# A change to a kernel

A Trainium2 kernel in Tile for eight cores. Each change is traced through the code before it is run; then its result is given, and at the end why.

## The inputs

From the reference program:

~~~python
kernel_name = 'mk_recurrent_d1_jaxref_r8_56355d'
~~~

The reference program's inputs, by name, type and shape, before any split over the cores:

~~~text
L0_attn_x: bfloat16 [4, 1024, 256]
L0_attn_w_q: bfloat16 [256, 256]
L0_attn_w_k: bfloat16 [256, 64]
L0_attn_w_v: bfloat16 [256, 64]
L0_attn_w_o: bfloat16 [256, 256]
L0_attn_attn_norm_w: bfloat16 [256]
L0_attn_moe_norm_w: bfloat16 [256]
L0_attn_gate_w: bfloat16 [256, 8]
L0_attn_w1: bfloat16 [8, 256, 128]
L0_attn_w3: bfloat16 [8, 256, 128]
L0_attn_w2: bfloat16 [8, 128, 256]
L0_ffn_gate_w: bfloat16 [704, 256]
L0_ffn_up_w: bfloat16 [704, 256]
L0_ffn_down_w: bfloat16 [256, 704]
L0_ffn_gate_s: bfloat16 [704]
L0_ffn_up_s: bfloat16 [704]
L0_ffn_down_s: bfloat16 [256]
~~~

## The kernel

This version passes the check below. Lines that stand in the diff are not repeated here, as marked.

~~~python
import numpy as np
import concourse.bass as bass
import concourse.tile as tile
from concourse import mybir
from concourse.masks import make_identity
F32 = mybir.dt.float32
BF = mybir.dt.bfloat16
FP = mybir.dt.float16
FR = mybir.dt.float32r
AF = mybir.ActivationFunctionType
ALU = mybir.AluOpType
AX = mybir.AxisListType
ET = mybir.EngineType
# ... lines 14 to 26 stand in the diff
        c, s = np.cos(ang.astype(np.float64)) * scale, np.sin(ang.astype(np.float64)) * scale
        cc = np.repeat(c, 2, axis=-1)
        ss = np.stack([-s, s], axis=-1).reshape(cc.shape)
# ... lines 30 to 53 stand in the diff
        tc.psum_pool(name="pss", bufs=2) as pss,
# ... lines 55 to 218 stand in the diff
            V.tensor_tensor(q1[:], pq[:].rearrange("p (h f) -> p h f", h=16), qc.unsqueeze(1).to_broadcast([128, 16, 16]), ALU.mult)
            qv = pq[:].rearrange("p (h f t) -> p h f t", h=16, t=2)
# ... lines 221 to 265 stand in the diff
            for b in range(nb):
                last = b == nb - 1
                lo = 64 if last else 0
# ... lines 269 to 282 stand in the diff
                        for r in range(4):
                            PE.matmul(O[lo:128, 4 * g + r, :], pt[:, gg, r * w:(r + 1) * w], Va[:, b, g, :],
                                      start=first, stop=last, skip_group_check=True)
                            first = False
            rz = wk.tile([128, 16], F32, name="rz")
# ... lines 288 to 293 stand in the diff
            aoT = wk.tile([128, 2, 128], FP, name="aoT")
            V.tensor_copy(aoT[:], pat[:])
            po = psm.tile([128, 256], F32, name="po", tag="m")
            for c in range(2):
                PE.matmul(po[:], aoT[:, c], wo[:, c], start=c == 0, stop=c == 1)
            s1 = wk.tile([128, 256], F32, name="s1")
            V.tensor_tensor(s1[:], po[:], xno[:, j], ALU.add)
            sq = wk.tile([128, 256], BF, name="sq")
            ss = wk.tile([128, 1], F32, name="ss")
            S.activation(sq[:], s1[:], AF.Square, accum_out=ss[:])
# ... lines 304 to 317 stand in the diff
            lg = wk.tile([128, 8], F32, name="lg")
            V.tensor_copy(lg[:], pl[:])
            mx = wk.tile([128, 8], F32, name="mx")
            V.max(mx[:], lg[:])
            nb_ = wk.tile([128, 1], F32, name="nb_")
            V.tensor_scalar(nb_[:], mx[:, 0:1], mx[:, 1:2], -0.5, ALU.add, ALU.mult)
            th = wk.tile([128, 8], F32, name="th")
            S.activation(th[:], lg[:], AF.Tanh, bias=nb_[:])
            ge = wk.tile([128, 8], F32, name="ge")
            V.tensor_scalar(ge[:], lg[:], mx[:, 1:2], 0.25, ALU.is_ge, ALU.mult)
            cw = wk.tile([128, 8], BF, name="cw")
            V.scalar_tensor_tensor(cw[:], th[:], 1.0, ge[:], ALU.add, ALU.mult)
            hT = wk.tile([128, 8, 128], BF, name="hT")
            for hh in range(2):
                pg = psm.tile([128, 4, 128], F32, name="pg2", tag="m")
                pu = psm.tile([128, 4, 128], F32, name="pu2", tag="m")
                for e4 in range(4):
# ... lines 335 to 340 stand in the diff
                for e4 in range(4):
                    e = hh * 4 + e4
                    PE.matmul(pc[:, e4], cw[:, e:e + 1].to_broadcast([128, 128]), ident[:], start=True, stop=True)
                sg = wk.tile([128, 4, 128], BF, name="sg2")
                th2 = wk.tile([128, 4, 128], BF, name="th2")
                S.activation(th2[:], pg[:], AF.Tanh, scale=0.5)
                V.scalar_tensor_tensor(sg[:], th2[:], 1.0, pg[:], ALU.add, ALU.mult)
                su = wk.tile([128, 4, 128], BF, name="su2")
                V.tensor_tensor(su[:], pu[:], sg[:], ALU.mult)
                V.tensor_tensor(hT[:, hh * 4:hh * 4 + 4], pc[:], su[:], ALU.mult)
            py = psm.tile([128, 256], F32, name="py2", tag="m")
            for e in range(8):
                PE.matmul(py[:], hT[:, e], w2[:, e], start=e == 0, stop=e == 7)
# ... lines 354 to 367 stand in the diff
~~~

## The check

Each version is built for the chip and then run in the instruction-level simulator with its race detector on. The run must end, and the outputs must be finite and agree with the reference within bounds. A version can fail by a data race, a semaphore race, a deadlock, NaN or inf, wrong values, a read of memory that it has not written, or a refusal by the build. The simulator fills memory that was never written with NaN and refuses most reads of bytes that still belong to an earlier tile. Tile gives a tile its slot at its first write; tiles of one tag take their slots in the order in which the code first writes them, while other ready work may be reordered; a deadlock over slots is found when the kernel is built.

## Change 1, to the kernel above

~~~diff
--- before.py
+++ after.py
@@ -14,13 +14,14 @@
 EPS = 1e-5
 NEG = -30000.0
 def input_shard_spec():
-    return {"L0_attn_x": (("core_a", "core_b"), None, None)}
+    return {}
 def _tables():
     half = 8
     inv = 1.0 / (10000.0 ** (np.arange(half, dtype=np.float64) / half))
     part = np.arange(128)
-    par, i64 = part // 64, part % 64
-    posk = 128 * np.arange(8)[None, :] + (2 * i64 + par)[:, None]
+    a, i64 = part % 2, part // 2
+    par = np.stack([a, 1 - a])
+    posk = 128 * np.arange(8)[None, None, :] + (2 * i64 + par)[:, :, None]
     posq = 256 * np.arange(4)[None, None, :] + 2 * part[None, :, None] + np.arange(2)[:, None, None]
     def cs(pos, scale):
         ang = pos[..., None].astype(np.float32) * inv.astype(np.float32)
@@ -30,24 +31,16 @@
         return cc, ss
     kc, ks = cs(posk, 1.0)
     qc, qs = cs(posq, 0.25)
-    tk = np.concatenate([kc.reshape(128, 128), ks.reshape(128, 128)], 1)
     mrow = -1.5 * np.sqrt(np.log(1.0 + posq))
-    tq = np.concatenate([qc.reshape(2, 128, 64), qs.reshape(2, 128, 64), mrow], 2)
-    iq = np.arange(64)
-    mask = np.zeros((2, 128, 64), np.float32)
-    for p in range(2):
-        mask[p] = np.where((2 * i64 + par)[:, None] > 2 * iq[None, :] + p, NEG, 0.0)
-    return tk.astype(np.float32), tq.astype(np.float32), mask.astype(np.float32)
+    mask = np.where((2 * i64 + par)[:, :, None] > 2 * np.arange(64)[None, None, :] + np.arange(2)[:, None, None], NEG, 0.0)
+    tab = np.concatenate([kc.reshape(2, 128, 128), ks.reshape(2, 128, 128), qc.reshape(2, 128, 64), qs.reshape(2, 128, 64), mrow, mask], 2)
+    return tab.astype(np.float32)
 def kernel(tc, ins, outs):
     nc = tc.nc
     out = outs[0]
     V, S, G, PE = nc.vector, nc.scalar, nc.gpsimd, nc.tensor
-    tk_np, tq_np, mask_np = _tables()
-    tk_d = nc.inline_tensor(tk_np, name="tabk")
-    tq_d = nc.inline_tensor(tq_np, name="tabq")
-    mask_d = nc.inline_tensor(mask_np, name="tabm")
+    tab_d = nc.inline_tensor(_tables(), name="tabs")
     x = ins["L0_attn_x"]
-    xv = x[0].rearrange("(j i p) d -> i j p d", i=128, p=2)
     with (
         tc.sbuf_pool(name="cst", bufs=1) as cst,
         tc.sbuf_pool(name="wk", bufs=2) as wk,
@@ -55,164 +48,145 @@
         tc.psum_pool(name="pso", bufs=1) as pso,
         tc.psum_pool(name="psm", bufs=3) as psm,
     ):
-        xs = cst.tile([128, 4, 2, 256], BF, name="xs")
-        for j in range(4):
-            nc.sync.dma_start(out=xs[:, j], in_=xv[:, j])
         wq = cst.tile([128, 2, 384], BF, name="wq")
-        nc.scalar.dma_start(out=wq[:, :, 0:256], in_=ins["L0_attn_w_q"].rearrange("(c d) n -> d c n", d=128))
-        nc.scalar.dma_start(out=wq[:, :, 256:320], in_=ins["L0_attn_w_k"].rearrange("(c d) n -> d c n", d=128))
-        nc.scalar.dma_start(out=wq[:, :, 320:384], in_=ins["L0_attn_w_v"].rearrange("(c d) n -> d c n", d=128))
-        anB = cst.tile([128, 256], BF, name="anB")
-        nc.scalar.dma_start(out=anB[:], in_=ins["L0_attn_attn_norm_w"][:].partition_broadcast(128))
-        tabk = cst.tile([128, 256], F32, name="tabk_s")
-        nc.scalar.dma_start(out=tabk[:], in_=tk_d[:, :])
-        p_sp = nc.sync.partition_id() % 2
-        tabq = cst.tile([128, 132], F32, name="tabq_s")
-        nc.sync.dma_start(out=tabq[:], in_=tq_d[bass.ds(p_sp, 1), :, :].rearrange("a p f -> (a p) f"))
-        maskf = cst.tile([128, 64], F32, name="maskf")
-        nc.sync.dma_start(out=maskf[:], in_=mask_d[bass.ds(p_sp, 1), :, :].rearrange("a p f -> (a p) f"))
-        xo = cst.tile([128, 4, 256], BF, name="xo")
-        nc.sync.dma_start(out=xo[:], in_=xv[:, :, bass.ds(p_sp, 1), :].rearrange("i j a d -> i j (a d)"))
-        gT = cst.tile([128, 2, 704], BF, name="gT")
-        uT = cst.tile([128, 2, 704], BF, name="uT")
-        dT = cst.tile([128, 6, 256], BF, name="dT")
-        for c in range(2):
-            nc.sync.dma_start_transpose(gT[:, c, :], ins["L0_ffn_gate_w"][:, c * 128:(c + 1) * 128])
-            nc.sync.dma_start_transpose(uT[:, c, :], ins["L0_ffn_up_w"][:, c * 128:(c + 1) * 128])
-        for k in range(6):
-            n = 128 if k < 5 else 64
-            nc.sync.dma_start_transpose(dT[0:n, k, :], ins["L0_ffn_down_w"][:, k * 128:k * 128 + n])
+        S.dma_start(out=wq[:, :, 256:320], in_=ins["L0_attn_w_k"].rearrange("(c d) n -> d c n", d=128))
+        S.dma_start(out=wq[:, :, 320:384], in_=ins["L0_attn_w_v"].rearrange("(c d) n -> d c n", d=128))
+        S.dma_start(out=wq[:, :, 0:256], in_=ins["L0_attn_w_q"].rearrange("(c d) n -> d c n", d=128))
+        nwT = cst.tile([128, 2, 2], BF, name="nwT")
+        S.dma_start(out=nwT[:, 0], in_=ins["L0_attn_attn_norm_w"][:].rearrange("(c d) -> d c", d=128))
+        pid = nc.sync.partition_id()
+        p_sp = pid % 2
+        xb = x[bass.ds(pid // 2, 1), :, :].rearrange("b (j i p) d -> i (b j) p d", i=128, p=2)
+        xs = cst.tile([128, 2, 4, 256], BF, name="xs")
+        tab = cst.tile([128, 452], F32, name="tab_s")
+        for jj in range(2):
+            for a in range(2):
+                nc.sync.dma_start(out=xs[:, a, 2 * jj:2 * jj + 2], in_=xb[:, 2 * jj:2 * jj + 2, bass.ds(p_sp if a == 0 else 1 - p_sp, 1), :].rearrange("i j a d -> i j (a d)"))
+            if jj == 0:
+                nc.sync.dma_start(out=tab[:], in_=tab_d[bass.ds(p_sp, 1), :, :].rearrange("a p f -> (a p) f"))
+        tabk_c = tab[:, 0:128].rearrange("p (b f) -> p b f", b=8)
+        tabk_s = tab[:, 128:256].rearrange("p (b f t) -> p b f t", b=8, t=2)
+        maskf = tab[:, 388:452]
+        gn = cst.tile([128, 2, 6, 256], BF, name="gn")
+        for n, nm in enumerate(("L0_ffn_gate_w", "L0_ffn_up_w")):
+            nc.sync.dma_start(out=gn[:, n, 0:5], in_=ins[nm][0:640, :].rearrange("(k p) d -> p k d", p=128))
+            nc.sync.dma_start(out=gn[:, n, 5], in_=ins[nm][576:704, :])
+        dn = cst.tile([128, 2, 704], BF, name="dn")
+        nc.sync.dma_start(out=dn[:], in_=ins["L0_ffn_down_w"].rearrange("(c p) i -> p c i", p=128))
         sc_b = cst.tile([128, 2, 6], BF, name="sc_b")
-        V.memset(sc_b[:], 0.0)
+        dsT = cst.tile([128, 2], BF, name="dsT")
+        nc.sync.dma_start(out=dsT[:], in_=ins["L0_ffn_down_s"][:].rearrange("(c d) -> d c", d=128))
         for n, nm in enumerate(("L0_ffn_gate_s", "L0_ffn_up_s")):
-            nc.scalar.dma_start(out=sc_b[:, n, 0:5], in_=ins[nm][0:640].rearrange("(k p) -> p k", p=128))
-            nc.scalar.dma_start(out=sc_b[0:64, n, 5:6], in_=ins[nm][640:704].rearrange("(k p) -> p k", p=64))
-        dsB = cst.tile([128, 256], BF, name="dsB")
-        nc.scalar.dma_start(out=dsB[:], in_=ins["L0_ffn_down_s"][:].partition_broadcast(128))
-        mnB = cst.tile([128, 256], BF, name="mnB")
-        nc.scalar.dma_start(out=mnB[:], in_=ins["L0_attn_moe_norm_w"][:].partition_broadcast(128))
+            nc.sync.dma_start(out=sc_b[:, n, 0:5], in_=ins[nm][0:640].rearrange("(k p) -> p k", p=128))
+            nc.sync.dma_start(out=sc_b[:, n, 5:6], in_=ins[nm][576:704].rearrange("(k p) -> p k", p=128))
         wo = cst.tile([128, 2, 256], BF, name="wo")
-        nc.scalar.dma_start(out=wo[:], in_=ins["L0_attn_w_o"].rearrange("(c d) n -> d c n", d=128))
+        nc.sync.dma_start(out=wo[:], in_=ins["L0_attn_w_o"].rearrange("(c d) n -> d c n", d=128))
         gw = cst.tile([128, 2, 8], BF, name="gw")
-        nc.scalar.dma_start(out=gw[:], in_=ins["L0_attn_gate_w"].rearrange("(c d) n -> d c n", d=128))
+        nc.sync.dma_start(out=gw[:], in_=ins["L0_attn_gate_w"].rearrange("(c d) n -> d c n", d=128))
+        nc.sync.dma_start(out=nwT[:, 1], in_=ins["L0_attn_moe_norm_w"][:].rearrange("(c d) -> d c", d=128))
         w1 = cst.tile([128, 2, 8, 128], BF, name="w1")
         w3 = cst.tile([128, 2, 8, 128], BF, name="w3")
         w2 = cst.tile([128, 8, 256], BF, name="w2")
         for c in range(2):
-            nc.scalar.dma_start(out=w1[:, c], in_=ins["L0_attn_w1"][:, c * 128:(c + 1) * 128, :].rearrange("e d i -> d e i"))
-            nc.scalar.dma_start(out=w3[:, c], in_=ins["L0_attn_w3"][:, c * 128:(c + 1) * 128, :].rearrange("e d i -> d e i"))
-        nc.scalar.dma_start(out=w2[:], in_=ins["L0_attn_w2"].rearrange("e i d -> i e d"))
+            nc.sync.dma_start(out=w1[:, c], in_=ins["L0_attn_w1"][:, c * 128:(c + 1) * 128, :].rearrange("e d i -> d e i"))
+            nc.sync.dma_start(out=w3[:, c], in_=ins["L0_attn_w3"][:, c * 128:(c + 1) * 128, :].rearrange("e d i -> d e i"))
+        nc.sync.dma_start(out=w2[:], in_=ins["L0_attn_w2"].rearrange("e i d -> i e d"))
+        epsb = cst.tile([128, 2], F32, name="epsb")
+        V.memset(epsb[:, 0:1], EPS)
+        V.memset(epsb[:, 1:2], EPS * EPS)
+        dum = cst.tile([128, 2], F32, name="dum")
+        S.activation(dum[:, 0:1], epsb[:, 0:1], AF.Sqrt)
+        mhalf = cst.tile([128, 1], F32, name="mhalf")
+        G.memset(mhalf[:], -0.5)
+        identf = cst.tile([128, 128], F32, name="identf")
+        make_identity(nc, identf[:])
+        identh = cst.tile([128, 128], FP, name="identh")
+        V.tensor_copy(identh[:], identf[:])
         ident = cst.tile([128, 128], BF, name="ident")
-        make_identity(nc, ident[:])
-        mhalf = cst.tile([128, 8], F32, name="mhalf")
-        G.memset(mhalf[:], -0.5)
-        Kp = cst.tile([128, 8, 2, 2, 64], FP, name="Kp")
-        G.memset(Kp[:], 0.0)
-        G.memset(Kp[:, :, :, :, 48:49], 1.0)
-        Qp = cst.tile([128, 4, 2, 4, 2, 64], FP, name="Qp")
-        G.memset(Qp[:], 0.0)
+        V.tensor_copy(ident[:], identf[:])
+        Kp = cst.tile([128, 8, 4, 64], FP, name="Kp")
+        V.memset(Kp[:, :, :, 48:64].bitcast(mybir.dt.uint16), 0x3C00)
+        Qp = cst.tile([128, 4, 16, 64], FP, name="Qp")
+        G.memset(Qp[:, :, :, 48:64], 0.0)
         Va = cst.tile([128, 8, 4, 17], FP, name="Va")
         G.memset(Va[:, :, :, 16:17], 1.0)
-        epsb = cst.tile([128, 1], F32, name="epsb")
-        V.memset(epsb[:], EPS)
         wr = cst.tile([128, 2, 384], FR, name="wr")
+        S.copy(wr[:, :, 256:384], wq[:, :, 256:384])
         for c in range(2):
-            G.tensor_copy(wr[:, c], wq[:, c])
-        identf = cst.tile([128, 128], F32, name="identf")
-        make_identity(nc, identf[:])
-        identr = cst.tile([128, 128], FR, name="identr")
-        G.tensor_copy(identr[:], identf[:])
-        identh = cst.tile([128, 128], FP, name="identh")
-        G.tensor_copy(identh[:], identf[:])
-        maskb = cst.tile([128, 64], BF, name="maskb")
-        G.tensor_copy(maskb[:], maskf[:])
-        scf = cst.tile([128, 2, 6], F32, name="scf")
-        G.tensor_copy(scf[:], sc_b[:])
-        sch = cst.tile([128, 6], F32, name="sch")
-        G.tensor_scalar(sch[:], scf[:, 0], 0.5, 0.0, ALU.mult, ALU.add)
-        scp = cst.tile([128, 6], F32, name="scp")
-        G.tensor_tensor(scp[:], sch[:], scf[:, 1], ALU.mult)
-        for k in range(6):
-            n = 128 if k < 5 else 64
-            G.tensor_tensor(dT[0:n, k, :], dT[0:n, k, :], dsB[0:n, :], ALU.mult)
-        xnT = cst.tile([128, 2, 4, 2, 2, 64], FR, name="xnT")
-        xqT = cst.tile([128, 2, 4, 128], FR, name="xqT")
+            for gp in range(2):
+                S.copy(wr[:, c, 128 * gp:128 * gp + 128].rearrange("p (r g f) -> p r g f", r=4, g=2),
+                       wq[:, c, 128 * gp:128 * gp + 128].rearrange("p (g r f) -> p r g f", r=4, g=2))
+        nwf = cst.tile([128, 2, 2], F32, name="nwf")
+        V.tensor_copy(nwf[:, 0], nwT[:, 0])
+        xnT = cst.tile([128, 2, 4, 128, 2], FR, name="xnT")
         xoT = cst.tile([128, 2, 4, 128], FP, name="xoT")
         xno = cst.tile([128, 4, 256], FP, name="xno")
         KT = cst.tile([128, 2, 8, 128], FP, name="KT")
         QT = cst.tile([128, 2, 4, 4, 128], FP, name="QT")
-        p_v = nc.vector.partition_id() % 2
-        for j in range(4):
-            st = wk.tile([128, 2, 6], F32, name="st")
-            mv = wk.tile([128, 2, 2], F32, name="mv")
+        gTu = cst.tile([128, 2, 6, 2, 128], BF, name="gTu")
+        dT = cst.tile([128, 6, 2, 128], BF, name="dT")
+        gff = cst.tile([128, 4, 256], BF, name="gff")
+        hd = cst.tile([128, 6, 512], BF, name="hd")
+        mine = [cst.tile([128, 256], BF, name=f"mine{j}") for j in range(4)]
+        every = [cst.tile([128, 8, 256], BF, name=f"every{j}") for j in range(4)]
+        lnst = {}
+        def stats(jj):
+            st = cst.tile([128, 4, 6], F32, name=f"st{jj}")
+            mv = cst.tile([128, 4, 2], F32, name=f"mv{jj}")
             for a in range(2):
-                V.bn_stats(st[:, a], xs[:, j, a])
-                V.bn_aggr(mv[:, a], st[:, a])
-            sd = wk.tile([128, 2], F32, name="sd")
-            S.activation(sd[:], mv[:, :, 1], AF.Sqrt, bias=epsb[:])
-            rs = wk.tile([128, 2], F32, name="rs")
-            V.reciprocal(rs[:], sd[:])
-            v2 = wk.tile([128, 2], F32, name="v2")
-            V.tensor_tensor(v2[:], mv[:, :, 1], rs[:], ALU.mult)
-            V.tensor_tensor(v2[:], v2[:], rs[:], ALU.mult)
-            sd2 = wk.tile([128, 2], F32, name="sd2")
-            S.activation(sd2[:], v2[:], AF.Sqrt, bias=epsb[:])
-            rr = wk.tile([128, 2], F32, name="rr")
-            V.reciprocal(rr[:], sd2[:])
-            V.tensor_tensor(rr[:], rr[:], rs[:], ALU.mult)
-            h = wk.tile([128, 2, 256], F32, name="h")
+                for u in range(2):
+                    V.bn_stats(st[:, 2 * a + u], xs[:, a, 2 * jj + u])
+                    V.bn_aggr(mv[:, 2 * a + u], st[:, 2 * a + u])
+            sd = cst.tile([128, 6], F32, name=f"sd{jj}")
+            S.activation(sd[:, 0:4], mv[:, :, 1], AF.Sqrt, bias=epsb[:, 1:2], scale=1.0 + EPS)
+            S.activation(sd[:, 4:6], mv[:, 0:2, 1], AF.Sqrt, bias=epsb[:, 0:1])
+            rr = cst.tile([128, 6], F32, name=f"rr{jj}")
+            V.reciprocal(rr[:], sd[:])
+            lnst[jj] = (mv, rr)
+            if jj == 1:
+                S.activation(dum[:, 1:2], sd[:, 0:1], AF.Exp)
+        def prep(j):
+            mv, rr = lnst[j // 2]
+            u = j % 2
             xc = wk.tile([128, 2, 256], F32, name="xc")
             for a in range(2):
-                V.tensor_scalar(xc[:, a], xs[:, j, a], mv[:, a, 0:1], rr[:, a:a + 1], ALU.subtract, ALU.mult)
-                G.tensor_tensor(h[:, a], xc[:, a], anB[:], ALU.mult)
-            rso = wk.tile([128, 2], F32, name="rso")
-            V.tensor_copy(rso[:, 0:1], mv[:, bass.ds(p_v, 1), 0])
-            V.tensor_copy(rso[:, 1:2], rs[:, bass.ds(p_v, 1)])
-            V.tensor_scalar(xno[:, j], xo[:, j], rso[:, 0:1], rso[:, 1:2], ALU.subtract, ALU.mult)
+                (V if a == 0 else G).tensor_scalar(xc[:, a], xs[:, a, j], mv[:, 2 * a + u, 0:1], rr[:, 2 * a + u:2 * a + u + 1], ALU.subtract, ALU.mult)
             for c in range(2):
                 pT = psm.tile([128, 2, 128], F32, name="pT", tag="m")
                 for a in range(2):
-                    PE.transpose(pT[:, a], h[:, a, c * 128:(c + 1) * 128], identf[:])
-                S.copy(xnT[:, c, j], pT[:].rearrange("p a (h i) -> p h a i", h=2))
-            pX = psm.tile([128, 2, 128], FP, name="pX", tag="m")
-            for c in range(2):
-                PE.transpose(pX[:, c], xno[:, j, c * 128:(c + 1) * 128], identh[:])
-            S.copy(xoT[:, :, j], pX[:])
-            V.tensor_copy(xqT[:, :, j, :].rearrange("p c (h i) -> p c h i", h=2),
-                          xnT[:, :, j, :, bass.ds(p_v, 1), :].rearrange("p c h a i -> p c h (a i)"))
+                    PE.transpose(pT[:, a], xc[:, a, c * 128:(c + 1) * 128], identf[:])
+                S.activation(xnT[:, c, j].rearrange("p i a -> p a i"), pT[:], AF.Copy, scale=nwf[:, 0, c:c + 1])
             pk = psm.tile([128, 2, 128], F32, name="pk", tag="m")
             for hh in range(2):
                 for c in range(2):
-                    PE.matmul(pk[:, hh], xnT[:, c, j, hh].rearrange("p a i -> p (a i)"), wr[:, c, 256:384], start=c == 0, stop=c == 1)
+                    PE.matmul(pk[:, hh], xnT[:, c, j, 64 * hh:64 * hh + 64].rearrange("p i a -> p (i a)"), wr[:, c, 256:384], start=c == 0, stop=c == 1)
+            pq = psm.tile([128, 256], F32, name="pq", tag="m")
+            for c in range(2):
+                PE.matmul(pq[:], xnT[:, c, j, :, 0], wr[:, c, 0:256], start=c == 0, stop=c == 1)
             b0 = 2 * j
-            kv = pk[:, :, 0:64].rearrange("p h (g f t) -> p h g f t", g=4, t=2)
-            tc_ = tabk[:, 0:128].rearrange("p (b f) -> p b f", b=8)[:, b0:b0 + 2]
-            ts_ = tabk[:, 128:256].rearrange("p (b f t) -> p b f t", b=8, t=2)[:, b0:b0 + 2]
             k1 = wk.tile([128, 2, 4, 16], F32, name="k1")
             k2 = wk.tile([128, 2, 4, 8, 2], F32, name="k2")
             k3 = wk.tile([128, 2, 4, 16], F32, name="k3")
-            for hh in range(2):
-                V.tensor_tensor(k1[:, hh], pk[:, hh, 0:64].rearrange("p (g f) -> p g f", g=4),
-                                tc_[:, hh].unsqueeze(1).to_broadcast([128, 4, 16]), ALU.mult)
-                for t in range(2):
-                    V.tensor_tensor(k2[:, hh, :, :, t], kv[:, hh, :, :, 1 - t], ts_[:, hh, :, t].unsqueeze(1).to_broadcast([128, 4, 8]), ALU.mult)
+            V.tensor_tensor(k1[:], pk[:, :, 0:64].rearrange("p h (g f) -> p h g f", g=4),
+                            tabk_c[:, b0:b0 + 2].unsqueeze(2).to_broadcast([128, 2, 4, 16]), ALU.mult)
+            kv = pk[:, :, 0:64].rearrange("p h (g f t) -> p h g f t", g=4, t=2)
+            for t in range(2):
+                V.tensor_tensor(k2[:, :, :, :, t], kv[:, :, :, :, 1 - t],
+                                tabk_s[:, b0:b0 + 2, :, t].unsqueeze(2).to_broadcast([128, 2, 4, 8]), ALU.mult)
+            S.copy(Va[:, b0:b0 + 2, :, 0:16], pk[:, :, 64:128].rearrange("p h (g f) -> p h g f", g=4))
             G.tensor_tensor(k3[:], k1[:], k2[:].rearrange("p h g f t -> p h g (f t)"), ALU.add)
-            for hh in range(2):
-                kph = Kp[:, b0 + hh].rearrange("p x y s -> p (x y) s")
-                G.tensor_copy(kph[:, :, 0:16], k3[:, hh])
-                G.tensor_copy(kph[:, :, 32:48], k3[:, hh])
-                G.tensor_tensor(kph[:, :, 16:32], k3[:, hh], kph[:, :, 0:16], ALU.subtract)
-            S.copy(Va[:, b0:b0 + 2, :, 0:16], pk[:, :, 64:128].rearrange("p h (g f) -> p h g f", g=4))
+            kp = Kp[:, b0:b0 + 2].rearrange("p b g s -> p (b g) s")
+            k3v = k3[:].rearrange("p h g f -> p (h g) f")
+            G.tensor_copy(kp[:, :, 0:16], k3v)
+            G.tensor_copy(kp[:, :, 32:48], k3v)
+            G.tensor_tensor(kp[:, :, 16:32], k3v, kp[:, :, 0:16], ALU.subtract)
             pkt = psm.tile([128, 2, 2, 128], FP, name="pkt", tag="m")
             for hh in range(2):
                 for gp in range(2):
-                    PE.transpose(pkt[:, gp, hh], Kp[:, b0 + hh, gp].rearrange("p g s -> p (g s)"), identh[:])
-            V.tensor_copy(KT[:, :, b0:b0 + 2, :], pkt[:])
-            pq = psm.tile([128, 256], F32, name="pq", tag="m")
-            for c in range(2):
-                PE.matmul(pq[:], xqT[:, c, j], wr[:, c, 0:256], start=c == 0, stop=c == 1)
-            qc = tabq[:, 16 * j:16 * j + 16]
-            qs = tabq[:, 64 + 16 * j:64 + 16 * j + 16].rearrange("p (f t) -> p f t", t=2)
+                    PE.transpose(pkt[:, gp, hh], Kp[:, b0 + hh, 2 * gp:2 * gp + 2].rearrange("p g s -> p (g s)"), identh[:])
+            (V.tensor_copy if j > 1 else S.copy)(KT[:, :, b0:b0 + 2, :], pkt[:])
+            qc = tab[:, 256 + 16 * j:272 + 16 * j]
+            qs = tab[:, 320 + 16 * j:336 + 16 * j].rearrange("p (f t) -> p f t", t=2)
             q1 = wk.tile([128, 16, 16], F32, name="q1")
             q2 = wk.tile([128, 16, 8, 2], F32, name="q2")
             q3 = wk.tile([128, 16, 16], F32, name="q3")
@@ -221,45 +195,75 @@
             for t in range(2):
                 V.tensor_tensor(q2[:, :, :, t], qv[:, :, :, 1 - t], qs[:, :, t].unsqueeze(1).to_broadcast([128, 16, 8]), ALU.mult)
             V.tensor_tensor(q3[:], q1[:], q2[:].rearrange("p h f t -> p h (f t)"), ALU.add)
+            qp = Qp[:, j]
+            S.copy(qp[:, :, 0:32].rearrange("p h (u f) -> p h u f", u=2), q3[:].unsqueeze(2).to_broadcast([128, 16, 2, 16]))
             l1 = wk.tile([128, 16], F32, name="l1")
             V.tensor_reduce(l1[:], q3[:], axis=AX.X, op=ALU.add, apply_absolute_value=True)
-            for gp in range(2):
-                qd = Qp[:, j, gp]
-                src = q3[:, 8 * gp:8 * gp + 8].rearrange("p (g r) f -> p r g f", g=2)
-                G.tensor_copy(qd[:, :, :, 0:16], src)
-                G.tensor_copy(qd[:, :, :, 16:32], src)
-                V.tensor_tensor(qd[:, :, :, 32:48], src, qd[:, :, :, 0:16], ALU.subtract)
-                V.tensor_scalar(qd[:, :, :, 48], l1[:, 8 * gp:8 * gp + 8].rearrange("p (g r) -> p r g", g=2), tabq[:, 128 + j:129 + j], None, ALU.mult)
+            V.tensor_scalar(qp[:, :, 48], l1[:], tab[:, 384 + j:385 + j], None, ALU.mult)
+            V.tensor_tensor(qp[:, :, 32:48], q3[:], qp[:, :, 0:16], ALU.subtract)
             pqt = psm.tile([128, 2, 4, 128], FP, name="pqt", tag="m")
             for gp in range(2):
                 for r in range(4):
-                    PE.transpose(pqt[:, gp, r], Qp[:, j, gp, r].rearrange("p g s -> p (g s)"), identh[:])
-            V.tensor_copy(QT[:, :, j], pqt[:])
-        gff = cst.tile([128, 4, 256], BF, name="gff")
-        hd = cst.tile([128, 6, 512], BF, name="hd")
-        for k in range(6):
-            n = 128 if k < 5 else 64
+                    PE.transpose(pqt[:, gp, r], Qp[:, j, 8 * gp + 2 * r:8 * gp + 2 * r + 2].rearrange("p g s -> p (g s)"), identh[:])
+            (V.tensor_copy if j > 1 else S.copy)(QT[:, :, j], pqt[:])
+        def prep_own(j):
+            mv, rr = lnst[j // 2]
+            u = j % 2
+            G.tensor_scalar(xno[:, j], xs[:, 0, j], mv[:, u, 0:1], rr[:, 4 + u:5 + u], ALU.subtract, ALU.mult)
+            pX = psm.tile([128, 2, 128], FP, name="pX", tag="m")
+            for c in range(2):
+                PE.transpose(pX[:, c], xno[:, j, c * 128:(c + 1) * 128], identh[:])
+            S.copy(xoT[:, :, j], pX[:])
+        scf = cst.tile([128, 2, 6], F32, name="scf")
+        sch = cst.tile([128, 6], F32, name="sch")
+        scp = cst.tile([128, 6], F32, name="scp")
+        dsf = cst.tile([128, 2], F32, name="dsf")
+        def ffn_weights():
+            G.tensor_copy(nwf[:, 1], nwT[:, 1])
+            G.tensor_copy(scf[:], sc_b[:])
+            G.tensor_scalar(sch[:], scf[:, 0], 0.5, 0.0, ALU.mult, ALU.add)
+            G.tensor_tensor(scp[:], sch[:], scf[:, 1], ALU.mult)
+            G.memset(scp[0:64, 5:6], 0.0)
+            G.tensor_scalar(dsf[:], dsT[:], 0.5, 0.0, ALU.mult, ALU.add)
+            for c in range(2):
+                G.tensor_scalar(dn[:, c], dn[:, c], dsf[:, c:c + 1], 0.0, ALU.mult, ALU.add)
+            for n in range(2):
+                for k0 in (0, 4):
+                    kn = min(4, 6 - k0)
+                    pw = psm.tile([128, 4, 2, 128], BF, name="pw", tag="m")
+                    for k in range(kn):
+                        for c in range(2):
+                            PE.transpose(pw[:, k, c], gn[:, n, k0 + k, c * 128:(c + 1) * 128], ident[:])
+                    S.copy(gTu[:, n, k0:k0 + kn], pw[:, 0:kn])
+            for k0 in (0, 4):
+                kn = min(4, 6 - k0)
+                pw = psm.tile([128, 4, 2, 128], BF, name="pw", tag="m")
+                for k in range(kn):
+                    i0 = 128 * (k0 + k) if k0 + k < 5 else 576
+                    for c in range(2):
+                        PE.transpose(pw[:, k, c], dn[:, c, i0:i0 + 128], ident[:])
+                S.copy(dT[:, k0:k0 + kn], pw[:, 0:kn])
+        def ffn_hidden(k):
             pg = psm.tile([128, 512], F32, name="pg", tag="m")
             pu = psm.tile([128, 512], F32, name="pu", tag="m")
             for c in range(2):
-                PE.matmul(pg[0:n, :], gT[:, c, k * 128:k * 128 + n], xoT[:, c].rearrange("p j i -> p (j i)"), start=c == 0, stop=c == 1)
-            for c in range(2):
-                PE.matmul(pu[0:n, :], uT[:, c, k * 128:k * 128 + n], xoT[:, c].rearrange("p j i -> p (j i)"), start=c == 0, stop=c == 1)
+                PE.matmul(pg[:], gTu[:, 0, k, c], xoT[:, c].rearrange("p j i -> p (j i)"), start=c == 0, stop=c == 1)
+            for c in range(2):
+                PE.matmul(pu[:], gTu[:, 1, k, c], xoT[:, c].rearrange("p j i -> p (j i)"), start=c == 0, stop=c == 1)
             th = wk.tile([128, 512], BF, name="thf")
-            S.activation(th[0:n, :], pg[0:n, :], AF.Tanh, scale=sch[0:n, k:k + 1])
+            S.activation(th[:], pg[:], AF.Tanh, scale=sch[:, k:k + 1])
             sg = wk.tile([128, 512], BF, name="sg")
-            V.scalar_tensor_tensor(sg[0:n, :], th[0:n, :], 1.0, pg[0:n, :], ALU.add, ALU.mult)
-            V.scalar_tensor_tensor(hd[0:n, k, :], pu[0:n, :], scp[0:n, k:k + 1], sg[0:n, :], ALU.mult, ALU.mult)
-        for j in range(4):
+            V.scalar_tensor_tensor(sg[:], th[:], 1.0, pg[:], ALU.add, ALU.mult)
+            V.scalar_tensor_tensor(hd[:, k, :], pu[:], scp[:, k:k + 1], sg[:], ALU.mult, ALU.mult)
+        def ffn_out(j):
             py = psm.tile([128, 256], F32, name="py", tag="m")
             for k in range(6):
-                n = 128 if k < 5 else 64
-                PE.matmul(py[:], hd[0:n, k, j * 128:(j + 1) * 128], dT[0:n, k, :], start=k == 0, stop=k == 5)
+                PE.matmul(py[:], hd[:, k, j * 128:(j + 1) * 128], dT[:, k].rearrange("p c i -> p (c i)"), start=k == 0, stop=k == 5)
             th = wk.tile([128, 256], BF, name="thg")
-            S.activation(th[:], py[:], AF.Tanh, scale=0.5)
+            S.activation(th[:], py[:], AF.Tanh)
             V.scalar_tensor_tensor(gff[:, j], th[:], 1.0, py[:], ALU.add, ALU.mult)
-        mine = cst.tile([128, 4, 256], BF, name="mine")
-        for j in range(4):
+        Os = {}
+        def attn(j):
             O = pso.tile([128, 16, 17], F32, name="O")
             nb = 2 * j + 2
             first = True
@@ -269,14 +273,14 @@
                 w = 128 - lo
                 for gp in range(2):
                     sp = pss.tile([128, 2, 512], F32, name="sp")
+                    diag = b >= 2 * j
                     for gg in range(2):
-                        g = 2 * gp + gg
-                        diag = b >= 2 * j
                         PE.matmul(sp[:, gg, 0:4 * w], KT[64 * gg:64 * gg + 49, gp, b, :], QT[64 * gg:64 * gg + 49, gp, j, :, lo:128], start=True, stop=not diag)
-                        if diag:
+                    if diag:
+                        for gg in range(2):
                             PE.matmul(sp[:, gg, 0:4 * w].rearrange("p (r q) -> p r q", r=4)[:, :, 0:64], ident[:],
                                       maskb[:].unsqueeze(1).to_broadcast([128, 4, 64]), start=False, stop=True)
-                    pt = wk.tile([128, 2, 512], BF, name="pt", bufs=3)
+                    pt = wk.tile([128, 2, 512], BF, name="pt", bufs=4)
                     S.activation(pt[:, :, 0:4 * w], sp[:, :, 0:4 * w], AF.Exp)
                     for gg in range(2):
                         g = 2 * gp + gg
@@ -288,6 +292,9 @@
             V.reciprocal(rz[:], O[:, :, 16])
             ao = wk.tile([128, 16, 16], FP, name="ao")
             V.tensor_tensor(ao[:], O[:, :, 0:16], rz[:].unsqueeze(2).to_broadcast([128, 16, 16]), ALU.mult)
+            Os[j] = ao
+        def post(j, tail=False):
+            ao = Os[j]
             pat = psm.tile([128, 2, 128], FP, name="pat", tag="m")
             for c in range(2):
                 PE.transpose(pat[:, c], ao[:].rearrange("p h f -> p (h f)")[:, c * 128:(c + 1) * 128], identh[:])
@@ -304,14 +311,15 @@
             ms = wk.tile([128, 1], F32, name="ms")
             G.tensor_scalar(ms[:], ss[:], 1.0 / 256, EPS, ALU.mult, ALU.add)
             rstd = wk.tile([128, 1], F32, name="rstd")
-            G.tensor_tensor(rstd[:], ms[:], mhalf[:, 0:1], ALU.pow)
+            G.tensor_tensor(rstd[:], ms[:], mhalf[:], ALU.pow)
             hm = wk.tile([128, 256], FP, name="hm")
-            V.scalar_tensor_tensor(hm[:], s1[:], rstd[:], mnB[:], ALU.mult, ALU.mult)
+            (V if tail else G).tensor_scalar(hm[:], s1[:], rstd[:], None, ALU.mult)
             pht = psm.tile([128, 2, 128], FP, name="pht", tag="m")
             for c in range(2):
                 PE.transpose(pht[:, c], hm[:, c * 128:(c + 1) * 128], identh[:])
             hmT = wk.tile([128, 2, 128], FP, name="hmT")
-            V.tensor_copy(hmT[:], pht[:])
+            for c in range(2):
+                V.tensor_scalar(hmT[:, c], pht[:, c], nwf[:, 1, c:c + 1], None, ALU.mult)
             pl = psm.tile([128, 8], F32, name="pl", tag="m")
             for c in range(2):
                 PE.matmul(pl[:], hmT[:, c], gw[:, c], start=c == 0, stop=c == 1)
@@ -335,6 +343,8 @@
                     e = hh * 4 + e4
                     for c in range(2):
                         PE.matmul(pg[:, e4], w1[:, c, e], hmT[:, c], start=c == 0, stop=c == 1)
+                for e4 in range(4):
+                    e = hh * 4 + e4
                     for c in range(2):
                         PE.matmul(pu[:, e4], w3[:, c, e], hmT[:, c], start=c == 0, stop=c == 1)
                 pc = psm.tile([128, 4, 128], F32, name="pc2", tag="m")
@@ -354,14 +364,40 @@
             s2 = wk.tile([128, 256], F32, name="s2")
             V.tensor_tensor(s2[:], py[:], s1[:], ALU.add)
             s3 = wk.tile([128, 256], F32, name="s3")
-            V.scalar_tensor_tensor(s3[:], s2[:], 0.5, gff[:, j], ALU.mult, ALU.mult)
-            G.tensor_tensor(mine[:, j], s3[:], xo[:, j], ALU.add)
-        every = cst.tile([128, 8, 1024], BF, name="every")
-        with tc.collective(replica_groups=[list(range(8))], shared_outs=[every[:]], sems=1) as cc:
-            (recv,) = cc.sems
-            inc = cc.remote_dma_broadcast_einops(every[:], mine[:].rearrange("p j d -> p (j d)"), remote_sem=recv, repeat="R p f -> S p R f")
-            cc.wait_inc(recv, inc, acquire=[every[:]])
-        for r in range(8):
-            eng = nc.sync if r % 2 == 0 else nc.scalar
-            eng.dma_start(out=out[r // 2].rearrange("(j i p) d -> i j p d", i=128, p=2)[:, :, r % 2, :],
-                          in_=every[:, r].rearrange("p (j d) -> p j d", j=4))
+            E = V if tail else G
+            E.tensor_tensor(s3[:], s2[:], gff[:, j], ALU.mult)
+            E.tensor_tensor(mine[j][:], s3[:], xs[:, 0, j], ALU.add)
+        def send(j):
+            with tc.collective(replica_groups=[list(range(8))], shared_outs=[every[j][:]], sems=1) as cc:
+                (recv,) = cc.sems
+                inc = cc.remote_dma_broadcast_einops(every[j][:], mine[j][:], remote_sem=recv, repeat="R p f -> S p R f")
+                cc.wait_inc(recv, inc, acquire=[every[j][:]])
+            for b in range(4):
+                nc.sync.dma_start(out=out[b, 256 * j:256 * j + 256, :].rearrange("(i p) d -> i p d", p=2), in_=every[j][:, 2 * b:2 * b + 2])
+        maskb = cst.tile([128, 64], BF, name="maskb")
+        stats(0)
+        G.tensor_copy(maskb[:], maskf)
+        prep(0)
+        prep(1)
+        stats(1)
+        attn(0)
+        prep(2)
+        ffn_weights()
+        attn(1)
+        prep(3)
+        for j in range(4):
+            prep_own(j)
+        attn(2)
+        for k in range(6):
+            ffn_hidden(k)
+        for j in range(4):
+            ffn_out(j)
+        post(0)
+        post(1)
+        attn(3)
+        send(0)
+        send(1)
+        post(2)
+        send(2)
+        post(3, tail=True)
+        send(3)
~~~

### Trace

1. Hunks in order.
   - Shard spec `{}`; tables merged into one `[2,128,452]`.
   - Loads: `xs [128,2,4,256]`, `tab`, `gn`, `dn`, `nwT`. The DMA transposes are gone.
   - Constants: `Kp`, `Qp`, `wr` layouts and `epsb [128,2]`.
   - LayerNorm in `stats`; K/Q work in `prep`; `prep_own`.
   - FFN weights by PE transposes, tag "m".
   - `attn`: the two score matmuls now precede the masks; `pt` has bufs=4; `ao` is kept in `Os`.
   - `post`: norm weight applied after the transpose; w1/w3 matmul loops split; the tail picks V or G.
   - `send(j)`: four collectives over `mine[j]`, `every[j]`, and a new call order.

2. Input indexing. x is now unsharded; `xb = x[bass.ds(pid // 2, 1), ...]` picks the batch. For core 5: batch 2, `p_sp` 1; a=0 loads parity 1 and a=1 loads `1 - p_sp` = 0. The DMA shapes are [128,2,256] on both sides. `out[b]` takes `every[j][:, 2 * b:2 * b + 2]`, so ranks 4 and 5 give batch 2 with parities 0 and 1. This agrees with the old `out[r // 2]`, `r % 2`.

3. Tables. Column m of the pk stationary operand is `xnT[:, c, j, 64*hh + m//2, m%2]`. For p=1 and m=0, slot a=0 has true parity 1, and `par[1]` = 1-a = 1. The position is 256j+128hh+2(m//2)+par, which is `posk` at b=2j+hh. Widths 128+128+64+64+4+64 sum to 452; slices 256, 320, 384 and 388 match the reads. The mask compares 2·i64+par with 2·iq+p, the old rule under the new row order.

4. Does the single LayerNorm formula match? Old: rs²=1/(v+e), v2=v/(v+e), rr=rs/sqrt(v2+e), hence 1/sqrt(v+e·v+e²). New: Sqrt with `scale=1.0 + EPS` and bias `EPS * EPS`: equal. `rr[:, 4+u]` comes from `mv[:, 0:2, 1]`, the own rows, with bias EPS. The norm weight is indexed by d, which is the partition after the transpose, so `scale=nwf[:, 0, c:c + 1]` is right. `nwf[:, 0]` is written before `prep(0)`, and `nwf[:, 1]` in `ffn_weights`, before `post(0)`.

5. Head order. `wr` column gp·128+r·32+g·16+f takes wq column gp·128+g·64+r·16+f. New head 8gp+2r+g is thus old head 8gp+4g+r. The slice `8 * gp + 2 * r : +2` puts g=0 at partitions 0-63 and g=1 at 64-127, which is what `QT[64 * gg:64 * gg + 49, gp, j]` reads. O uses 4g+r with g=2gp+gg, the old order.

6. Are all transposed bytes written? `Kp` 0:16, 16:32 and 32:48 are written per j; 48:64 is 0x3C00, fp16 one. `Qp` gets 0:32 by S, 32:48 by V, 48 by V over G's zero memset, and 49:64 zero. Only rows 0..48 enter the score, so the extra ones in Kp do not count. No unwritten byte remains.

7. Operand rank. The widest new V operand is `kv[:, :, :, :, 1 - t]` with free dims h,g,f: three. The Trainium skill gives tensor_tensor three 3-D patterns, and the old `src` in the `qd` subtraction already had three free dims r,g,f. No G operand is in PSUM: `k3`, `xc`, `xno`, `hm` and `dn` live in SBUF.

8. FFN tail. Slot k=5 holds rows 576..703, so 576..639 occur twice. `G.memset(scp[0:64, 5:6], 0.0)` follows the product, and `hd = pu*scp*sg` becomes zero on partitions 0-63 with finite operands. `dT` k=5 starts at 576 too. Halving the down scale gives py/2: tanh(py/2), times py/2, is the old 0.5·gff, and `s3` drops its 0.5. Both `pw` passes (4, then 2) copy exactly what was transposed.

9. PSUM. sp is 4096 B, two banks, times 2; O is 1088 B, one; psm has three: eight. `pw` is 4·2·128·2 = 2048 B, one bank. Does moving the masks break accumulation? `sp[:, 0]` and `sp[:, 1]` fill different 2 KiB banks, so gg=1's start clears no bits of gg=0. Each pg2/pu2 group opens and closes before the next one in its own bank; the skill's rule against two open groups is kept.

10. Slots of "m" in prep: pT, pT, pk, pq, pkt, pqt. pq needs the first pT gone (S reads it), pkt the second, pqt needs one of pk, pq and pkt gone (its input Qp already needs V's reads of pq). None waits on a later tile.

11. Can `ao` deadlock? wk has bufs=2: ao0 and ao1 fill both, and `attn(2)` writes ao2 before `post(0)` in code. ao2 needs ao0 freed, by the `pat` transposes of `post(0)`. What must precede pat(0) in tag "m" and stands after `attn(2)` in code: pg/pu of six `ffn_hidden`, py of four `ffn_out`. Those read xoT, gTu, hd and dT, never ao2 or O2. Ready work may pass the blocked ao2 write, so pat(0) runs, ao0 frees, ao2 is written. No "ao" tile sits between. ao3 needs ao1, freed by `post(1)`, which precedes `attn(3)`. O3 waits for O2, freed by ao2. rz2 waits only for ao0's computation. The cycle does not form.

12. Collectives. Each `every[j]` is its own tile, written once, and `wait_inc` acquires it before the four output DMAs. All cores run one program in one order, so send(0) on one meets send(0) on the others. `mine[j]` is written in full by `E.tensor_tensor(mine[j][:], ...)`. Removing the DMA transposes also removes the transpose-versus-remote-write hazard.

13. Space. New tiles: gn 6 KiB, gTu 6, dT 3, dn 2.75; four `every` equal the old 16 KiB. The removed gT, uT, xqT, broadcasts and h offset much of it. No limit is near.

14. Weighing. No fault follows from the printed lines. The riskiest access is the third `ao` in two slots, closed by the independence of the `ffn_hidden`/`ffn_out` tiles from ao2. Remaining doubt lies in builder acceptance of `1 - p_sp`, `pid // 2` and a Copy with a pointer scale, on which the skill does not say. The version is forecast to pass.

Verdict before the run: it passes the check (chance of passing: 75 in 100).

### Result

The version passed the check.

## Why change 1 passed

A near version read memory that it had not written, or went out of bounds:

~~~text
concourse.bass_interp.WorkerFailure: Worker process crashed during simulation: 1 (exit code 1), 2 (exit code 1), 3 (exit code 1), 4 (exit code 1), 5 (exit code 1), 6 (exit code 1), 7 (exit code 1), 8 (exit code 1)
Worker 1 raised RuntimeError: Attempt to read data for sbuf tensor xno_183 (id: 32) accessed memory that's uninitialized
(The other workers' errors are in this exception's `raised`, and on stderr.)
~~~

From that version to this one:

~~~diff
--- before.py
+++ after.py
@@ -386,12 +386,12 @@
         attn(1)
         prep(3)
-        post(0)
-        attn(2)
         for j in range(4):
             prep_own(j)
+        attn(2)
         for k in range(6):
             ffn_hidden(k)
         for j in range(4):
             ffn_out(j)
+        post(0)
         post(1)
         attn(3)
~~~

The easiest place to break is the read of `xno` in `post`. The old kernel filled `xno[:, j]` inside its LayerNorm loop over j, far ahead of the attention. The change takes that write out and makes it `prep_own(j)`: `G.tensor_scalar(xno[:, j], xs[:, 0, j], ...)`. `post(j)` still reads it in `V.tensor_tensor(s1[:], po[:], xno[:, j], ALU.add)`, so the written call order now decides whether the bytes exist.

The near version called `post(0)` straight after `prep(3)`, with the loop `for j in range(4): prep_own(j)` still to come. Its message, "sbuf tensor xno_183 ... accessed memory that's uninitialized", names the tile; the `s1` addition is the only read of `xno` that the near version's order puts ahead of the write, since the transposes in `prep_own` follow it. The rule comes from the code and the message: a read written before its producer gets no wait for it, and reordering does not add one.

Here the `prep_own` loop precedes `attn(2)`, and `post(0)` stands after the `ffn_out` loop. That also puts `gff[:, 0]`, which `post(0)` reads in `E.tensor_tensor(s3[:], s2[:], gff[:, j], ALU.mult)`, after its write. The near version would have had that second early read as well; its run stopped at `xno` (not run). The later `post(0)` makes `ao` wait over two slots, but the feed-forward tiles in between do not need the third `ao`.

On a chip. No chip run of this version is shown, and a pass in the simulator leaves that open.

The trace in hindsight. The forecast was right, but the trace never checked that `xno` and `gff`, the tiles whose order matters most, are written before `post` reads them; step 7 names `xno` only for its memory. Step 11 came nearest: it placed `post(0)` after `ffn_hidden` and `ffn_out`, but only for `ao` slots. Its no-cycle finding is supported by the build.

Step 13 is false in "New tiles: ... dT 3": `dT` stood before as [128, 6, 256] in BF, 3072 B, the same size. Its four `every` at 16 KiB recount correctly.

Step 8 is false in "tanh(py/2), times py/2, is the old 0.5·gff": the code gives (tanh(py/2) + 1)·py/2.

The result settles step 14's doubts about `1 - p_sp`, `pid // 2` and the Copy with a pointer scale, for this build and simulator only.

To carry over. When a producer is moved out of an early loop into a helper that is called separately, list every tile that each later helper reads and check that the call writing that slice stands earlier in the code.
